# Low-pass conv block, rotary attention and top-two mixture-of-experts on image tokens

A Trainium2 kernel in raw Bass, and a series of changes to it. Each change is traced through the code, then its result is given.

The kernel runs four phases over 4096 tokens held as 32 tiles of 128: a conv block with a low-pass product, an attention block, top-two routing, and an expert feed-forward. Each phase opens its own stack of SBUF and PSUM buffers and one block in which the five engines run separate programs, ordered only by counting semaphores. Many semaphores are preset to `RING` = 2, so that `made(n)` means step n has been produced and `freed(n)` means the ring slot of step n - 2 has been consumed. The first two phases work on quads of four tiles. In the expert phase Pool gathers token rows into `xt` (`XR` slots), TensorE, ScalarE and VectorE form the expert products, and Pool scatters `y` (`YR` slots) with an add into `out`, counting completions on four `scattered` semaphores.

## The inputs

The reference program's inputs, by name, type and shape:

~~~text
x: float32 [16, 16, 16, 192]
L0_conv_W1: float32 [48, 192]
L0_conv_b1: float32 [48]
L0_conv_W2: float32 [192, 48]
L0_conv_b2: float32 [192]
L1_attn_Wq: float32 [192, 192]
L1_attn_bq: float32 [192]
L1_attn_Wk: float32 [192, 16]
L1_attn_bk: float32 [16]
L1_attn_Wv: float32 [192, 16]
L1_attn_bv: float32 [16]
L1_ffn_gate_w: float32 [8, 192]
L1_ffn_gate_bank: float32 [8, 192, 384]
L1_ffn_up_bank: float32 [8, 192, 384]
L1_ffn_down_bank: float32 [8, 384, 192]
~~~

## The kernel

This version passes the check below. Parts that the changes do not touch are left out, as marked.

~~~python
from contextlib import ExitStack
import concourse.bass as bass
from concourse import mybir
F32 = mybir.dt.float32
F32R = mybir.dt.float32r
I32 = mybir.dt.int32
ALU = mybir.AluOpType
ACT = mybir.ActivationFunctionType
AX = mybir.AxisListType
P = 128
IMAGES, SIDE, C = 16, 16, 192
SEQ = SIDE * SIDE
TOKENS = IMAGES * SEQ
DH = 48
DP = 64
CB = C - P
HEADS, HD = 12, 16
QW = C + 3 * HD
KC, VC = C, C + 2 * HD
EXPERTS, HID = 8, 384
TILES = TOKENS // P
QT = 4
QUADS = TILES // QT
HT, HR = 2, 4
LAG = 3
LAG_OUT = LAG + 1
RING = 2
XR = 12
AHEAD = XR - 2
YR = XR
SR = PADS = 4
TILES_USED = 2 * TOKENS // P + EXPERTS - 1
TILES_MAX = -(-TILES_USED // XR) * XR
GC = C + CB
ROW = GC + 8
EPS = 1e-5
SCALE = HD ** -0.5
def quad(i, s):
    return RING * i + s
def turned(i, r):
    return i + r // RING, r % RING
def made(n):
    return n + 1 + RING
def freed(n):
    return n + 1
def bcast(ap, axis, n):
    v = ap.unsqueeze(axis)
    shape = list(v.shape)
    shape[axis] = n
    return v.broadcast_to(shape)
def program(nc, x, xT, w1, w2, lowpass, wqkv, cos, sin, gate, wgu, down, tri, ident, iotas, ytab, out):
    rows = nc.dram_tensor("rows", [TOKENS + P, ROW], F32)
    x_tiles = x.rearrange("(t p) c -> p t c", p=P)
    row_tiles = rows[0:TOKENS, :].rearrange("(t p) c -> p t c", p=P)
    with ExitStack() as whole:
        def keep(name, shape, dt=F32):
            return whole.enter_context(nc.sbuf_tensor(name, shape, dt))
        wa_hi = keep("wa_hi", [P, EXPERTS, 2 * HID], F32R)
        wa_lo = keep("wa_lo", [P, EXPERTS, 2 * HID], F32R)
        wb_hi = keep("wb_hi", [P, EXPERTS, 2 * HID], F32R)
        wb_lo = keep("wb_lo", [P, EXPERTS, 2 * HID], F32R)
        wd = keep("wd", [P, EXPERTS, 3, 2, C], F32R)
        eye = keep("eye", [P, P])
        idx_map = keep("idx_map", [P, TILES_MAX, 2], I32)
        tile_exp = keep("tile_exp", [P, TILES_MAX], I32)
        switch = keep("switch", [P, TILES_MAX], I32)
        xs = keep("xs", [P, TILES, C])
        shift, rstd = keep("shift", [P, TILES]), keep("rstd", [P, TILES])
        lg = keep("lg", [P, TILES, EXPERTS])
        wqa, wqb = keep("wqa", [P, QW]), keep("wqb", [CB + 1, QW])
        ga, gb = keep("ga", [P, EXPERTS]), keep("gb", [CB, EXPERTS])
        cos_t, sin_t = keep("cos_t", [P, QT, 24]), keep("sin_t", [P, QT, 24])
        tables = [(dst[:, 2 * h:2 * h + 2, :], src.rearrange("(h p) d -> p h d", p=P))
                  for dst, src in ((cos_t, cos), (sin_t, sin)) for h in range(2)]
        later = [(wqa[:], wqkv[0:P, :]), (wqb[:], wqkv[P:C + 1, :]), (ga[:], gate[0:P, :]),
                 (gb[:], gate[P:C, :])] + tables
        down_in = whole.enter_context(nc.semaphore("down_in"))
        conv_phase(nc, xs, shift, rstd, x_tiles, xT, w1, w2, lowpass, wgu, wa_hi, wa_lo, wb_hi, wb_lo, ytab, eye, ident,
                   later, down, wd, down_in)
        attention_phase(nc, xs, shift, rstd, eye, wqa, wqb, cos_t, sin_t, ga, gb, rows, row_tiles, wd, down_in, lg, out)
        scattered = [whole.enter_context(nc.semaphore(f"scattered{s}")) for s in range(SR)]
        routing_phase(nc, lg, tri, iotas, row_tiles, idx_map, tile_exp, switch, out, scattered)
        expert_phase(nc, eye, rows, out, wa_hi, wa_lo, wb_hi, wb_lo, wd, idx_map, tile_exp, switch, scattered)
class Scope:
    def __init__(self, nc, stack, phase):
        self.nc, self.stack, self.phase = nc, stack, phase
    def sb(self, name, shape, dt=F32):
        return self.stack.enter_context(self.nc.sbuf_tensor(f"{self.phase}_{name}", shape, dt))
    def ps(self, name, shape):
        return self.stack.enter_context(self.nc.psum_tensor(f"{self.phase}_{name}", shape, F32))
    def sem(self, name):
        return self.stack.enter_context(self.nc.semaphore(f"{self.phase}_{name}"))
def conv_phase(nc, xs, shift, rstd, x_tiles, xT, w1, w2, lowpass, wgu, wa_hi, wa_lo, wb_hi, wb_lo, ytab, eye, ident,
               later, down, wd, down_in):
    with ExitStack() as stack:
# ... lines 96 to 129 left out
        with nc.Block() as block:
            @block.sync
            def _(sp):
                sp.wait_ge(wide, 2)
                sp.dma_start(w1a[:, 0:DH], w1[0:P, :]).then_inc(w1_in, 16)
                sp.dma_start(w1b[:, 0:DH], w1[P:C + 1, :]).then_inc(w1_in, 16)
                def load(i, s):
                    q = quad(i, s)
                    sp.wait_ge(w1_done, freed(q))
                    sp.dma_start(xta[:, s, :], xT[0:P, bass.ts(q, QT * P)]).then_inc(xt_in[s], 16)
                    sp.dma_start(xtb[0:CB, s, :], xT[P:C, bass.ts(q, QT * P)]).then_inc(xt_in[s], 16)
                def load_rows(i, s):
                    at = bass.ts(quad(i, s), QT)
                    sp.dma_start(xs[:, at, :], x_tiles[:, at, :]).then_inc(x_in[s], 16)
                def load_weights(i, s):
                    q = quad(i, s)
                    sp.wait_ge(lo_done, freed(q))
                    sp.wait_ge(lob_done, freed(q))
                    sp.dma_start(stage[:, s, 0], wgu[0:P, q, :]).then_inc(stage_in[s], 16)
                    for k in range(2):
                        sp.dma_start(stage[k * CB:(k + 1) * CB, s, 1], wgu[P:C, q, :]).then_inc(stage_in[s], 16)
                load(0, 0)
                load(0, 1)
                sp.dma_start(lp[:], lowpass.rearrange("(h p) s -> p h s", p=P)).then_inc(consts_in, 16)
                sp.wait_ge(w2_filled, 1)
                sp.dma_start(w2s[0:DH + 1, :], w2).then_inc(consts_in, 16)
                sp.dma_start(w2s[DP:DP + DH + 1, :], w2).then_inc(consts_in, 16)
                sp.dma_start(y_bias[:], ytab).then_inc(consts_in, 16)
                sp.dma_start(eye[:], ident).then_inc(consts_in, 16)
                load_rows(0, 0)
                load_rows(0, 1)
# ... lines 161 to 167 left out
                for dst, src in later:
                    sp.dma_start(dst, src).then_inc(later_in, 16)
                for e in range(EXPERTS):
                    sp.dma_start(wd[:, e, :, 1, :].bitcast(F32),
                                 down[e].rearrange("(k p) c -> p k c", p=P)).then_inc(down_in, 16)
                sp.wait_ge(later_in, 16 * len(later))
            @block.tensor
            def _(pe):
# ... lines 176 to 180 left out
                def in_product(i, s):
                    q = quad(i, s)
                    pe.wait_ge(xt_in[s], 32 * i + 32)
                    pe.wait_ge(gelu_done, freed(q))
                    for t in range(QT):
                        at = ps_w1[:, s, t * P:(t + 1) * P]
                        nc.tensor.matmul(at, xta[:, s, bass.ts(t, P)], w1a[:], start=True, stop=False)
                        last = nc.tensor.matmul(at, xtb[:, s, bass.ts(t, P)], w1b[:], start=False, stop=True)
                    last.then_inc(w1_done, 1)
                def lowpass_product(i, s):
                    q = quad(i, s)
                    pe.wait_ge(g_lo_done, made(q))
                    pe.wait_ge(abs_done, freed(q))
                    for h in range(2):
                        hi, lo = (v[:, s, h].rearrange("p m d -> p (m d)") for v in (g_hi, g_lo))
                        nc.tensor.matmul(ps_f[:, s, 0:SEQ], hi, lp_hi[:, h, :], start=(h == 0), stop=False)
                        nc.tensor.matmul(ps_f[:, s, 0:SEQ], hi, lp_lo[:, h, :], start=False, stop=False)
                        last = nc.tensor.matmul(ps_f[:, s, 0:SEQ], lo, lp_hi[:, h, :], start=False, stop=(h == 1))
                    last.then_inc(fft_done, 1)
# ... lines 200 to 226 left out
            def _(act):
# ... lines 228 to 232 left out
                nc.scalar.activation(lp_hi[:], lp[:], ACT.Copy)
                nc.scalar.activation(w2_hi[:], w2s[:], ACT.Copy).then_inc(const_hi_done, 1)
                def gelu(i, s):
                    q = quad(i, s)
# ... lines 237 to 242 left out
                    act.wait_ge(g_made, q + 1)
                    nc.scalar.activation(g_hi[:, s], g[:, s], ACT.Copy).then_inc(gelu_done, 1)
                def magnitude(i, s):
                    q = quad(i, s)
# ... lines 247 to 254 left out
                def split(i, s):
                    act.wait_ge(stage_in[s], 48 * i + 48)
                    nc.scalar.activation(wa_hi[:, quad(i, s), :], stage[:, s, 0], ACT.Copy)
                    nc.scalar.activation(wb_hi[:, quad(i, s), :], stage[:, s, 1], ACT.Copy).then_inc(hi_done, 1)
                gelu(0, 0)
                gelu(0, 1)
# ... lines 261 to 282 left out
                def split(i, s):
                    q = quad(i, s)
                    pool.wait_ge(hi_done, made(q))
                    pool.sem_inc(pool_turn, 1)
                    nc.gpsimd.tensor_tensor(wa_lo[:, q, :], stage[:, s, 0], wa_hi[:, q, :].bitcast(F32),
                                            ALU.subtract).then_inc(lo_done, 1)
                def deviation(i, s):
                    row_deviation(nc, pool, quad(i, s), s, mv, vtmp, minus, half, shift, rstd, mv_done, eps_done,
                                  pow_done, mean_done, dev_done, pool_turn)
# ... lines 292 to 302 left out
            def _(dve):
                nc.vector.memset(w1a[:], 0.0).then_inc(wide, 1)
                nc.vector.memset(w1b[:], 0.0).then_inc(wide, 1)
                nc.vector.memset(xtb[CB:CB + 1, :, :], 1.0).then_inc(bias_row, 1)
                nc.vector.memset(w2s[:], 0.0).then_inc(w2_filled, 1)
                dve.sem_inc(added, RING)
# ... lines 309 to 327 left out
                def g_low(i, s):
                    q = quad(i, s)
                    dve.wait_ge(gelu_done, made(q))
                    dve.wait_ge(fft_done, freed(q))
                    nc.vector.tensor_tensor(g_lo[:, s], g[:, s], g_hi[:, s].bitcast(F32),
                                            ALU.subtract).then_inc(g_lo_done, 1)
                def yt_low(i, s):
                    q = quad(i, s)
                    dve.wait_ge(abs_done, made(q))
                    dve.wait_ge(w2_done, freed(q))
                    for m in range(2):
                        b, o = slice(DP * m, DP * (m + 1)), slice(DP * (1 - m), DP * (2 - m))
                        ins = nc.vector.tensor_tensor(yt_hl[o, s, m, :], yt[b, s], yt_hl[b, s, m, :].bitcast(F32),
                                                      ALU.subtract)
                    ins.then_inc(yt_lo_done, 1)
                def split(i, s):
                    q = quad(i, s)
                    dve.wait_ge(hi_done, made(q))
                    nc.vector.tensor_tensor(wb_lo[:, q, :], stage[:, s, 1], wb_hi[:, q, :].bitcast(F32),
                                            ALU.subtract).then_inc(lob_done, 1)
# ... lines 348 to 364 left out
                finish(last, 1)
def row_statistics(nc, dve, q, s, xs, stats, mv, written, stats_done, mv_done, pow_done, mean_done, dve_turn):
    dve.wait_ge(written, made(q))
    dve.sem_inc(dve_turn, 1)
# ... lines 369 to 377 left out
    ins.then_inc(mv_done, 1)
def row_deviation(nc, pool, q, s, mv, vtmp, minus, half, shift, rstd, mv_done, eps_done, pow_done, mean_done,
                  dev_done, pool_turn):
    pool.wait_ge(mv_done, made(q))
# ... lines 382 to 391 left out
    nc.gpsimd.tensor_tensor(shift[:, bass.ts(q, QT)], minus[:, s, :], rstd[:, bass.ts(q, QT)],
                            ALU.mult).then_inc(dev_done, 1)
def normalise(nc, q, xs, shift, rstd, dst):
    for t in range(QT):
        at = QT * q + t
        ins = nc.vector.tensor_scalar(dst[:, t, :], xs[:, at, :], rstd[:, bass.ds(at, 1)],
                                      shift[:, bass.ds(at, 1)], ALU.mult, ALU.add)
    return ins
def normalise_on_scalar(nc, q, xs, shift, rstd, dst):
    for t in range(QT):
        at = QT * q + t
        ins = nc.scalar.activation(dst[:, t, :], xs[:, at, :], ACT.Identity, bias=shift[:, bass.ds(at, 1)],
                                   scale=rstd[:, bass.ds(at, 1)])
    return ins
def transposes(nc, src, eye, bank_a, bank_b):
    for t in range(QT):
        nc.tensor.transpose(bank_a[:, bass.ts(t, P)], src[:, t, 0:P], eye[:])
        ins = nc.tensor.transpose(bank_b[0:CB, bass.ts(t, P)], src[:, t, P:C], eye[:])
    return ins
def attention_phase(nc, xs, shift, rstd, eye, wqa, wqb, cos_t, sin_t, ga, gb, rows, row_tiles, wd, down_in, lg, out):
    with ExitStack() as stack:
        a = Scope(nc, stack, "attn")
        xn, xr = a.sb("xn", [P, RING, QT, C]), a.sb("xr", [P, RING, QT, C])
        xa, xb = a.sb("xa", [P, RING, QT * P]), a.sb("xb", [CB + 1, RING, QT * P])
        ra, rb = a.sb("ra", [P, QT * P]), a.sb("rb", [CB, QT * P])
        qkv = a.sb("qkv", [P, RING, QT, QW])
        ka, kb, kr = a.sb("ka", [P, QT, 24]), a.sb("kb", [P, QT, 24]), a.sb("kr", [P, QT, 24])
        kc, kd, kk = a.sb("kc", [P, QT, HD]), a.sb("kd", [P, QT, HD]), a.sb("kk", [P, RING, QT, HD])
        prod = a.sb("prod", [P, QT, HEADS, HD])
        score, diff = a.sb("score", [P, RING, QT * HEADS]), a.sb("diff", [P, RING, QT * HEADS])
        ex, den = a.sb("ex", [P, RING, QT * HEADS]), a.sb("den", [P, RING, QT * HEADS])
        rec, wt = a.sb("rec", [P, RING, QT * HEADS]), a.sb("wt", [P, RING, QT * HEADS])
        stats, mv = a.sb("stats", [P, RING, QT, 6]), a.sb("mv", [P, RING, QT, 2])
        vtmp, half = a.sb("vtmp", [P, RING, QT]), a.sb("half", [P, 1])
        minus = a.sb("minus", [P, RING, QT])
        zero = a.sb("zero", [P, ROW])
        ps_a, ps_b = a.ps("ps_a", [P, 512]), a.ps("ps_b", [CB, 512])
        ps_ra, ps_rb = a.ps("ps_ra", [P, 512]), a.ps("ps_rb", [CB, 512])
        ps_q = a.ps("ps_q", [P, RING, 2, 512])
        ps_lg = slice(2 * QW, 2 * QW + QT * EXPERTS)
        stored, filled, bias_row = a.sem("stored"), a.sem("filled"), a.sem("bias_row")
        xn_done, tr_done, ev_done = a.sem("xn_done"), a.sem("tr_done"), a.sem("ev_done")
        qkv_done, cp_done, kk_done = a.sem("qkv_done"), a.sem("cp_done"), a.sem("kk_done")
        rope_step = a.sem("rope_step")
        prod_done, score_done, diff_done = a.sem("prod_done"), a.sem("score_done"), a.sem("diff_done")
        ex_done, den_done, rec_done, wt_done = a.sem("ex_done"), a.sem("den_done"), a.sem("rec_done"), a.sem("wt_done")
        pv_done, res_done = a.sem("pv_done"), a.sem("res_done")
# ... lines 439 to 447 left out
        with nc.Block() as block:
            @block.sync
            def _(sp):
                for s in range(RING):
                    sp.sem_inc(rows_out[s], 32)
                sp.wait_ge(filled, 2)
                sp.dma_start(rows[TOKENS:TOKENS + P, :], zero[:]).then_inc(stored, 16)
                def store(i, s):
                    q = quad(i, s)
                    sp.wait_ge(xr_done, made(q))
                    sp.dma_start(row_tiles[:, bass.ts(q, QT), 0:C], xr[:, s]).then_inc(rows_out[s], 16)
                    sp.dma_start(row_tiles[:, bass.ts(q, QT), C:GC], xr[:, s, :, P:C]).then_inc(rows_out[s], 16)
                    sp.wait_ge(res_done, made(q))
                    sp.dma_start(out_tiles[:, bass.ts(q, QT), :], xs[:, bass.ts(q, QT), :]).then_inc(base_out[s], 16)
                with sp.Fori(0, QUADS // RING) as i:
                    for s in range(RING):
# ... lines 464 to 469 left out
            def _(pe):
# ... lines 471 to 474 left out
                def turn(i, s):
                    q = quad(i, s)
                    pe.wait_ge(xn_done, made(q))
                    pe.wait_ge(ev_done, q + RING)
                    transposes(nc, xn[:, s], eye, ps_a, ps_b).then_inc(tr_done, 1)
                def turn_route(i, s):
                    q = quad(i, s)
                    pe.wait_ge(xr_done, made(q))
                    pe.wait_ge(rev_done, q + RING)
                    transposes(nc, xr[:, s], eye, ps_ra, ps_rb).then_inc(rtr_done, 1)
                def products(i, s, project=True, route=True):
                    q = quad(i, s)
                    pe.wait_ge(cp_done, freed(q))
                    if project:
                        pe.wait_ge(ev_done, made(q))
                        for t in range(QT):
                            at = ps_q[:, s, t // 2, (t % 2) * QW:(t % 2 + 1) * QW]
                            nc.tensor.matmul(at, xa[:, s, bass.ts(t, P)], wqa[:], start=True, stop=False)
                            ins = nc.tensor.matmul(at, xb[:, s, bass.ts(t, P)], wqb[:], start=False, stop=True)
                    if route:
                        pe.wait_ge(rev_done, made(q - LAG_OUT))
                        for t in range(QT):
                            at = ps_q[:, s, 0, ps_lg.start + t * EXPERTS:ps_lg.start + (t + 1) * EXPERTS]
                            nc.tensor.matmul(at, ra[:, bass.ts(t, P)], ga[:], start=True, stop=False)
                            ins = nc.tensor.matmul(at, rb[:, bass.ts(t, P)], gb[:], start=False, stop=True)
                    ins.then_inc(qkv_done, 1)
                turn(0, 0)
                for n in range(QUADS + LAG_OUT):
                    products(*turned(0, n), project=n < QUADS, route=n >= LAG_OUT)
                    if n + 1 < QUADS:
                        turn(*turned(0, n + 1))
                    if 0 <= n - LAG < QUADS:
                        turn_route(*turned(0, n - LAG))
            @block.scalar
            def _(act):
# ... lines 510 to 514 left out
                def out_of_psum(i, s):
                    q = quad(i, s)
                    act.wait_ge(tr_done, made(q))
                    act.wait_ge(qkv_done, freed(q))
                    nc.scalar.activation(xa[:, s, :], ps_a[:], ACT.Copy)
                    nc.scalar.activation(xb[0:CB, s, :], ps_b[:], ACT.Copy).then_inc(ev_done, 1)
                def route_out_of_psum(i, s):
                    q = quad(i, s)
                    act.wait_ge(rtr_done, made(q))
                    nc.scalar.activation(ra[:], ps_ra[:], ACT.Copy)
                    nc.scalar.activation(rb[:], ps_rb[:], ACT.Copy).then_inc(rev_done, 1)
                def copy_products(i, s, project=True, route=True):
                    q = quad(i, s)
                    act.wait_ge(qkv_done, made(q))
                    if project:
                        act.wait_ge(prod_done, freed(q))
                        act.wait_ge(res_done, freed(q))
                        for h in range(2):
                            ins = nc.scalar.activation(qkv[:, s, 2 * h:2 * h + 2, :],
                                                       ps_q[:, s, h, 0:2 * QW].rearrange("p (t c) -> p t c", t=2), ACT.Copy)
                    if route:
                        ins = nc.scalar.activation(lg[:, bass.ts(q - LAG_OUT, QT), :],
                                                   ps_q[:, s, 0, ps_lg].rearrange("p (t e) -> p t e", t=QT), ACT.Copy)
                    ins.then_inc(cp_done, 1)
                def exponential(i, s):
                    q = quad(i, s)
                    act.wait_ge(diff_done, made(q))
                    nc.scalar.activation(ex[:, s], diff[:, s], ACT.Exp, scale=SCALE).then_inc(ex_done, 1)
                def split(e):
                    nc.scalar.activation(wd[:, e, :, 0, :], wd[:, e, :, 1, :].bitcast(F32), ACT.Copy).then_inc(hi_done, 1)
                def norm_route(i, s):
                    q = quad(i, s)
                    act.wait_ge(rows_out[s], 32 * i + 32)
                    act.wait_ge(rtr_done, freed(q))
                    act.wait_ge(dev_done, made(q))
                    normalise_on_scalar(nc, q, xs, shift, rstd, xr[:, s]).then_inc(xr_done, 1)
                out_of_psum(0, 0)
                act.wait_ge(down_in, 16 * EXPERTS)
                for e in range(EXPERTS):
                    split(e)
# ... lines 555 to 565 left out
            def _(pool):
# ... lines 567 to 571 left out
                def rotate_key(i, s):
# ... lines 573 to 576 left out
                    nc.gpsimd.tensor_tensor(ka[:], qkv[:, s, :, KC:KC + 24], cos_t[:], ALU.mult)
                    nc.gpsimd.tensor_tensor(kb[:], qkv[:, s, :, KC + 8:KC + 32], sin_t[:], ALU.mult).then_inc(rope_step, 1)
                    pool.wait_ge(rope_step, 3 * q + 1)
                    nc.gpsimd.tensor_tensor(kr[:], ka[:], kb[:], ALU.add).then_inc(rope_step, 1)
                    pool.wait_ge(rope_step, 3 * q + 2)
                    nc.gpsimd.tensor_tensor(kc[:], kr[:, :, 0:HD], cos_t[:, :, 0:HD], ALU.mult)
                    nc.gpsimd.tensor_tensor(kd[:], kr[:, :, 8:8 + HD], sin_t[:, :, 0:HD], ALU.mult).then_inc(rope_step, 1)
                    pool.wait_ge(rope_step, 3 * q + 3)
                    nc.gpsimd.tensor_tensor(kk[:, s], kc[:], kd[:], ALU.subtract).then_inc(kk_done, 1)
                def split(e):
                    pool.wait_ge(hi_done, e + 1)
                    pool.sem_inc(pool_turn, 1)
                    low = wd[:, e, :, 1, :]
                    nc.gpsimd.tensor_tensor(low, low.bitcast(F32), wd[:, e, :, 0, :].bitcast(F32), ALU.subtract)
# ... lines 591 to 601 left out
                def deviation(i, s):
                    row_deviation(nc, pool, quad(i, s), s, mv, vtmp, minus, half, shift, rstd, mv_done, eps_done,
                                  pow_done, mean_done, dev_done, pool_turn)
# ... lines 605 to 617 left out
            def _(dve):
                nc.vector.memset(xb[CB:CB + 1, :, :], 1.0).then_inc(bias_row, 1)
                for c in (xn_done, prod_done, score_done, diff_done, den_done, rec_done, wt_done, res_done,
                          stats_done, mv_done):
                    dve.sem_inc(c, RING)
                def norm(i, s):
                    q = quad(i, s)
                    dve.wait_ge(tr_done, freed(q))
                    normalise(nc, q, xs, shift, rstd, xn[:, s]).then_inc(xn_done, 1)
                def scores(i, s):
                    q = quad(i, s)
# ... lines 629 to 640 left out
                def weights(i, s):
                    q = quad(i, s)
                    dve.wait_ge(ex_done, made(q))
                    nc.vector.tensor_scalar(den[:, s], ex[:, s], float(HEADS), None, ALU.mult).then_inc(den_done, 1)
                    dve.wait_ge(den_done, made(q))
                    nc.vector.reciprocal(rec[:, s], den[:, s]).then_inc(rec_done, 1)
                    dve.wait_ge(rec_done, made(q))
                    dve.wait_ge(pv_done, freed(q))
                    nc.vector.tensor_tensor(wt[:, s], den[:, s], rec[:, s], ALU.mult).then_inc(wt_done, 1)
                def residual(i, s):
                    q = quad(i, s)
                    dve.wait_ge(pv_done, made(q))
                    at = xs[:, bass.ts(q, QT), :]
                    nc.vector.tensor_tensor(at, at, qkv[:, s, :, 0:C], ALU.add).then_inc(res_done, 1)
                    row_statistics(nc, dve, q, s, xs, stats, mv, res_done, stats_done, mv_done, pow_done, mean_done, dve_turn)
# ... lines 656 to 674 left out
def routing_phase(nc, lg, tri, iotas, row_tiles, idx_map, tile_exp, switch, out, scattered):
    E, T = EXPERTS, TILES
    with ExitStack() as stack:
# ... lines 678 to 710 left out
        with nc.Block() as block:
            @block.sync
            def _(sp):
                sp.dma_start(desc[:], iotas[1]).then_inc(desc_in, 16)
                for dst, src in consts:
                    sp.dma_start(dst[:], src).then_inc(consts_in, 16)
                sp.wait_ge(gates_done, 1)
                sp.dma_start(row_tiles[:, :, GC:ROW], gates[:]).then_inc(gates_out, 16)
                sp.wait_ge(gates_out, 16)
            @block.gpsimd
            def _(pool):
                nc.gpsimd.memset(ones[:], 1.0).then_inc(filled, 1)
                nc.gpsimd.memset(zero[:], 0.0).then_inc(filled, 1)
                pool.wait_ge(filled, 2)
                for k in range(PADS):
                    at = TOKENS + k * P
                    nc.gpsimd.dma_start(out[at:at + P, :], zero[:]).then_inc(scattered[k], 16)
                for k in range(PADS):
                    pool.wait_ge(scattered[k], 16)
            @block.scalar
            def _(act):
                act.wait_ge(diff_done, 1)
                nc.scalar.activation(pr[:], lg[:], ACT.Exp).then_inc(ex_done, 1)
                act.wait_ge(consts_in, 16 * len(consts))
                def token_at(i, s):
                    q = HR * i + s
                    act.wait_ge(hot_done, q + 1)
                    for k in range(2):
                        for t in range(HT):
                            ins = nc.scalar.activation(hot_a[:, s, k, t, :], hot_j[:, s, k, t, :], ACT.Copy,
                                                       scale=idp[:, k, bass.ds(HT * q + t, 1)])
                    ins.then_inc(hot_a_done, 1)
# ... lines 743 to 746 left out
            def _(pe):
# ... lines 748 to 752 left out
                nc.tensor.matmul(ps_p[:, 0:T * E], trit[:], flat, start=True, stop=True)
                nc.tensor.matmul(ps_t[:, 0:T * E], ones[:], flat, start=True, stop=True).then_inc(counted, 1)
                for q in range(TILES // HT):
                    s = q % HR
# ... lines 757 to 763 left out
            def _(dve):
                count = [0]
                def then(ins):
                    ins.then_inc(chain, 1)
                    count[0] += 1
                    dve.wait_ge(chain, count[0])
                tt2, ts = nc.vector.tensor_tensor, nc.vector.tensor_scalar
                def reduce(dst, src, op):
                    then(nc.vector.tensor_reduce(dst, src, AX.X, op))
                def over(ap):
                    return bcast(ap, 2, E)
                mx, sm, rs, p1, f1, p2, f2, dn, rd, g1, g2 = (red[:, k, :] for k in range(11))
                reduce(mx, lg[:], ALU.max)
                tt2(lg[:], lg[:], over(mx), ALU.subtract).then_inc(diff_done, 1)
                dve.wait_ge(ex_done, 1)
                reduce(sm, pr[:], ALU.add)
# ... lines 780 to 801 left out
                then(tt2(tmp2[:], m2[:], over(g2), ALU.mult))
                tt2(gates[:], tmp[:], tmp2[:], ALU.add).then_inc(gates_done, 1)
                dve.wait_ge(counted, 1)
                dve.wait_ge(consts_in, 16 * len(consts))
# ... lines 806 to 828 left out
                def hot(i, s):
                    q = HR * i + s
                    dve.wait_ge(map_done, q + 1)
                    keys = keyb[:, :, :, bass.ts(q, HT)]
                    tt2(hot_b[:, s], bcast(bcast(io[:], 1, HT), 1, 2), bcast(keys[:, 1], 3, P), ALU.is_equal)
                    tt2(hot_j[:, s], bcast(bcast(io[:, 0:TILES_MAX], 1, HT), 1, 2), bcast(keys[:, 0], 3, TILES_MAX),
                        ALU.is_equal).then_inc(hot_done, 1)
# ... lines 836 to 843 left out
                ts(switch[:], e_d[:], 16.0, None, ALU.mult)
                dve.wait_ge(map_done, TILES // HT + HR)
                then(nc.vector.tensor_copy(slot_v[:], ps_m[:, 0:TILES_MAX]))
                ts(slot_t[:], slot_v[:], 0.0, no_row[:, 0:1], ALU.is_equal, ALU.mult)
# ... lines 848 to 850 left out
def expert_phase(nc, eye, rows, out, wa_hi, wa_lo, wb_hi, wb_lo, wd, idx_map, tile_exp, switch, scattered):
    with ExitStack() as stack:
# ... lines 853 to 870 left out
        N = TILES_MAX
        REST = TILES_USED - (N - XR)
        with nc.Block() as block:
            @block.gpsimd
            def _(pool):
                def gather(j):
                    slot = j % XR
                    nc.gpsimd.indirect_dma_start(
                        xt[:, slot, :], None, rows.ap(),
                        bass.IndirectOffsetOnAxis(ap=idx_map[:, j, 0:1], axis=0)).then_inc(gathered[slot], 16)
                def scatter(j):
                    pool.wait_ge(y_done, made(j))
                    pool.wait_ge(clear, j + 1)
                    nc.gpsimd.indirect_dma_start(
                        out, bass.IndirectOffsetOnAxis(ap=idx_map[:, j, 1:2], axis=0),
                        y[:, j % YR, :], None, compute_op=ALU.add).then_inc(scattered[j % SR], 16)
                for j in range(AHEAD):
                    gather(j)
                for j in range(TILES_USED):
                    scatter(j)
                    if j + AHEAD < TILES_USED:
                        gather(j + AHEAD)
            @block.tensor
            def _(pe):
                for c in (xt_done, gate_done, up_done, ht_done, y_mm):
                    pe.sem_inc(c, RING)
                def expert(i, r):
                    return pe.value_load(tile_exp[0:1, bass.ds(XR * i + r, 1)]) % EXPERTS
                def turn_x(i, r):
                    j, n, slot = XR * i + r, i + r // XR, r % XR
                    pe.wait_ge(gathered[slot], 16 * n + 16)
                    nc.tensor.transpose(ps_x[:, 0:P], xt[:, slot, 0:P], eye[:])
                    nc.tensor.transpose(ps_x[:, P:2 * P], xt[:, slot, P:GC], eye[:]).then_inc(xt_done, 1)
                def product(r, e, dst, col, done):
                    s = r % RING
                    at = dst[:, s, 0:HID]
# ... lines 907 to 911 left out
                    nc.tensor.matmul(at, hb, wb_hi[:, e, w], start=False, stop=False)
                    nc.tensor.matmul(at, hb, wb_lo[:, e, w], start=False, stop=True).then_inc(done, 1)
                def turn_h(i, r):
                    j, s = XR * i + r, r % RING
                    pe.wait_ge(hid_done, made(j))
                    pe.wait_ge(h_lo_done, j + RING)
                    for k in range(3):
                        ins = nc.tensor.transpose(ps_h[:, bass.ts(k, P)], hid[:, s, bass.ts(k, P)], eye[:])
                    ins.then_inc(ht_done, 1)
                def down_product(r, e):
                    s = r % RING
                    both, first = ps_y[:, s, 0:2 * C], ps_y[:, s, 0:C]
                    for k in range(3):
                        hi, lo = h_hi[:, s, bass.ts(k, P)], h_lo[:, s, bass.ts(k, P)]
                        halves = wd[:, bass.ds(e, 1), k].rearrange("p e h c -> p (e h c)")
                        high = wd[:, bass.ds(e, 1), k, 0].rearrange("p e c -> p (e c)")
                        if k == 2:
                            nc.tensor.matmul(first, lo, high, start=False, stop=False)
                        ins = nc.tensor.matmul(both, hi, halves, start=(k == 0), stop=(k == 2))
                        if k < 2:
                            nc.tensor.matmul(first, lo, high, start=False, stop=False)
                    ins.then_inc(y_mm, 1)
                def gate_product(i, r, e):
                    pe.wait_ge(x_lob_done, made(XR * i + r))
                    product(r, e, ps_g, 0, gate_done)
                def up_product(r, e):
                    product(r, e, ps_u, HID, up_done)
                def steps(i, first, last, more=True):
                    e = {first: expert(i, first)}
                    for r in range(first, last):
                        gate_product(i, r, e[r])
                        if more or r + 1 < last:
                            turn_x(i, r + 1)
                        turn_h(i, r - 1)
                        up_product(r, e[r])
                        if r - 2 < first:
                            e[r - 2] = expert(i, r - 2)
                        if r + 1 < last:
                            e[r + 1] = expert(i, r + 1)
                        down_product(r - 2, e[r - 2])
                    return e
                turn_x(0, 0)
                for r in range(2):
                    e = expert(0, r)
                    gate_product(0, r, e)
                    turn_x(0, r + 1)
                    if r:
                        turn_h(0, r - 1)
                    up_product(r, e)
                with pe.Fori(0, N // XR - 1) as i:
                    steps(i, 2, XR + 2)
                n = N // XR - 1
# ... lines 964 to 969 left out
            def _(act):
                for c in (x_hi_done, silu_done, h_hi_done, weighed):
                    act.sem_inc(c, RING)
                def x_high(i, r):
                    j, s = XR * i + r, r % RING
                    act.wait_ge(xt_done, made(j))
                    nc.scalar.activation(x_hi[:, s, :], ps_x[:, 0:2 * P], ACT.Copy).then_inc(x_hi_done, 1)
                def silu(i, r):
                    j, s = XR * i + r, r % RING
                    act.wait_ge(gate_done, made(j))
                    nc.scalar.activation(sg[:, s, :], ps_g[:, s, 0:HID], ACT.Silu).then_inc(silu_done, 1)
                def h_high(i, r):
                    j, s = XR * i + r, r % RING
                    act.wait_ge(ht_done, made(j))
                    nc.scalar.activation(h_hi[:, s, :], ps_h[:, 0:HID], ACT.Copy).then_inc(h_hi_done, 1)
                def weigh(i, r):
                    j, slot, s = XR * i + r, r % XR, r % RING
                    e = act.value_load(tile_exp[0:1, bass.ds(j, 1)]) % EXPERTS
                    act.wait_ge(y_mm, made(j))
                    nc.scalar.activation(yy[:, s].rearrange("p h c -> p (h c)"), ps_y[:, s, 0:2 * C], ACT.Copy,
                                         scale=xt[:, slot, bass.ds(GC + e, 1)]).then_inc(weighed, 1)
                x_high(0, 0)
                x_high(0, 1)
                silu(0, 0)
                x_high(0, 2)
                h_high(0, 0)
                silu(0, 1)
                for r in range(2, XR + 2):
                    x_high(0, r + 1)
                    h_high(0, r - 1)
                    silu(0, r)
# ... lines 1001 to 1017 left out
            def _(dve):
# ... lines 1019 to 1026 left out
                def x_low(i, r):
                    j, s = XR * i + r, r % RING
                    dve.wait_ge(x_hi_done, made(j))
                    nc.vector.tensor_tensor(x_lo[:, s, :], ps_x[:, 0:P], x_hi[:, s, 0:P].bitcast(F32),
                                            ALU.subtract).then_inc(x_lo_done, 1)
                    b = x_hi[CB:P, s, P:2 * P]
                    nc.vector.tensor_tensor(b, ps_x[CB:P, P:2 * P], b.bitcast(F32), ALU.subtract).then_inc(x_lob_done, 1)
                def hidden(i, r):
                    j, s = XR * i + r, r % RING
                    dve.wait_ge(silu_done, made(j))
                    dve.wait_ge(up_done, made(j))
                    nc.vector.tensor_tensor(hid[:, s, :], ps_u[:, s, 0:HID], sg[:, s, :], ALU.mult).then_inc(hid_done, 1)
                def h_low(i, r):
                    j, s = XR * i + r, r % RING
                    dve.wait_ge(h_hi_done, made(j))
                    nc.vector.tensor_tensor(h_lo[:, s, :], ps_h[:, 0:HID], h_hi[:, s, :].bitcast(F32),
                                            ALU.subtract).then_inc(h_lo_done, 1)
                def add_parts(i, r, wait=True):
                    j, s = XR * i + r, r % RING
                    if wait:
                        dve.wait_ge(scattered[r % SR], 16 * (XR // SR * i + (r - YR) // SR) + 32)
                    dve.wait_ge(weighed, made(j))
                    nc.vector.tensor_tensor(y[:, r % YR, :], yy[:, s, 0], yy[:, s, 1], ALU.add).then_inc(y_done, 1)
                x_low(0, 0)
                x_low(0, 1)
                hidden(0, 0)
                x_low(0, 2)
                h_low(0, 0)
                hidden(0, 1)
                for r in range(2, XR + 2):
                    x_low(0, r + 1)
                    h_low(0, r - 1)
                    hidden(0, r)
                    add_parts(0, r - 2, wait=r - 2 >= YR)
                with dve.Fori(1, N // XR - 1) as i:
                    for r in range(2, XR + 2):
# ... lines 1063 to 1076 left out
            def _(sp):
                def landed(j):
                    sp.wait_ge(scattered[j % SR], 16 * (j // SR) + 32)
                def landed_if_switched(j):
                    moved = sp.value_load(may_meet[0:1, j + 1:j + 2], min_val=0, max_val=16)
                    sp.wait_ge(scattered[j % SR], moved + 16 * (j // SR) + 16)
                sp.dma_start(top[:], idx_map[P - 1:P, :, :]).then_inc(top_in, 16)
                sp.sem_inc(clear, 1)
# ... lines 1085 to 1092 left out
def kernel(**inputs):
# ... lines 1094 to 1112 left out
    iotas = [
        rep(np.arange(P)),
        rep(np.tile(EXPERTS - np.arange(EXPERTS), TILES)),
        rep(np.tile((np.arange(TILES) > 0), EXPERTS)),
        np.stack([token, token], 1),
        (TOKENS + 1 + p[:, None]).astype(f),
        (TOKENS + 1 + P * (np.arange(TILES_MAX) % PADS)[None, :] + p[:, None]).astype(f),
    ]
    ytab = np.zeros((P, 1), f)
    ytab[[DH, DP + DH]] = 1.0
    rows = lambda *v: np.ascontiguousarray(np.concatenate(v, 0))
    wk, bk = get["L1_attn_Wk"], get["L1_attn_bk"]
    wqkv = rows(np.concatenate([get["L1_attn_Wq"], wk, wk, get["L1_attn_Wv"]], 1),
                np.concatenate([get["L1_attn_bq"], bk, bk, get["L1_attn_bv"]])[None, :])
    arrays = {
        "x": np.ascontiguousarray(x),
        "xT": np.ascontiguousarray(x.T),
        "w1": rows(get["L0_conv_W1"].T, get["L0_conv_b1"][None, :]),
        "w2": rows(get["L0_conv_W2"].T, get["L0_conv_b2"][None, :]),
        "lowpass": low.astype(f),
        "wqkv": wqkv,
        "cos": np.concatenate([cos, cos, cos], 1),
        "sin": np.concatenate([-sin, sin, -sin], 1),
        "gate": np.ascontiguousarray(get["L1_ffn_gate_w"].T),
        "wgu": np.ascontiguousarray(np.concatenate([get["L1_ffn_gate_bank"], get["L1_ffn_up_bank"]], 2).transpose(1, 0, 2)),
        "down": np.ascontiguousarray(get["L1_ffn_down_bank"]),
        "tri": np.triu(np.ones((P, P), f), 1),
        "ident": np.eye(P, dtype=f),
        **{f"iota{k}": v for k, v in enumerate(iotas)},
        "ytab": ytab,
    }
    nc = bacc.Bacc("TRN2", target_bir_lowering=False, num_devices=1)
    ap = {k: nc.dram_tensor(f"in_{k}", v.shape, mb.dt.from_np(v.dtype), kind="ExternalInput").ap()
          for k, v in arrays.items()}
    out = nc.dram_tensor("out_0", (TOKENS + PADS * P, C), mb.dt.float32, kind="ExternalOutput").ap()
# ... lines 1148 to 1152 left out
~~~

## The check

Each version is built for the chip and then run in the instruction-level simulator with its race detector on. The run must end, and the outputs must be finite and agree with the reference within bounds. A version can fail by a data race (a PSUM bank conflict among them), a semaphore race, a deadlock, NaN or inf, wrong values, a read of memory that it has not written, or a refusal by the build. The simulator fills memory that was never written with NaN and refuses most reads of bytes that still belong to an earlier tile.

## Change 1, to the kernel above

~~~diff
--- before.py
+++ after.py
@@ -68,16 +68,15 @@
         shift, rstd = keep("shift", [P, TILES]), keep("rstd", [P, TILES])
         lg = keep("lg", [P, TILES, EXPERTS])
         wqa, wqb = keep("wqa", [P, QW]), keep("wqb", [CB + 1, QW])
-        ga, gb = keep("ga", [P, EXPERTS]), keep("gb", [CB, EXPERTS])
+        gates = keep("gates", [P, 6 * EXPERTS])
         cos_t, sin_t = keep("cos_t", [P, QT, 24]), keep("sin_t", [P, QT, 24])
         tables = [(dst[:, 2 * h:2 * h + 2, :], src.rearrange("(h p) d -> p h d", p=P))
                   for dst, src in ((cos_t, cos), (sin_t, sin)) for h in range(2)]
-        later = [(wqa[:], wqkv[0:P, :]), (wqb[:], wqkv[P:C + 1, :]), (ga[:], gate[0:P, :]),
-                 (gb[:], gate[P:C, :])] + tables
+        later = [(wqa[:], wqkv[0:P, :]), (wqb[:], wqkv[P:C + 1, :]), (gates[:], gate)] + tables
         down_in = whole.enter_context(nc.semaphore("down_in"))
         conv_phase(nc, xs, shift, rstd, x_tiles, xT, w1, w2, lowpass, wgu, wa_hi, wa_lo, wb_hi, wb_lo, ytab, eye, ident,
                    later, down, wd, down_in)
-        attention_phase(nc, xs, shift, rstd, eye, wqa, wqb, cos_t, sin_t, ga, gb, rows, row_tiles, wd, down_in, lg, out)
+        attention_phase(nc, xs, shift, rstd, eye, wqa, wqb, cos_t, sin_t, gates, rows, row_tiles, wd, down_in, lg, out)
         scattered = [whole.enter_context(nc.semaphore(f"scattered{s}")) for s in range(SR)]
         routing_phase(nc, lg, tri, iotas, row_tiles, idx_map, tile_exp, switch, out, scattered)
         expert_phase(nc, eye, rows, out, wa_hi, wa_lo, wb_hi, wb_lo, wd, idx_map, tile_exp, switch, scattered)
@@ -408,12 +407,12 @@
         nc.tensor.transpose(bank_a[:, bass.ts(t, P)], src[:, t, 0:P], eye[:])
         ins = nc.tensor.transpose(bank_b[0:CB, bass.ts(t, P)], src[:, t, P:C], eye[:])
     return ins
-def attention_phase(nc, xs, shift, rstd, eye, wqa, wqb, cos_t, sin_t, ga, gb, rows, row_tiles, wd, down_in, lg, out):
+def attention_phase(nc, xs, shift, rstd, eye, wqa, wqb, cos_t, sin_t, gates, rows, row_tiles, wd, down_in, lg, out):
     with ExitStack() as stack:
         a = Scope(nc, stack, "attn")
         xn, xr = a.sb("xn", [P, RING, QT, C]), a.sb("xr", [P, RING, QT, C])
         xa, xb = a.sb("xa", [P, RING, QT * P]), a.sb("xb", [CB + 1, RING, QT * P])
-        ra, rb = a.sb("ra", [P, QT * P]), a.sb("rb", [CB, QT * P])
+        ra = a.sb("ra", [P, 6 * P])
         qkv = a.sb("qkv", [P, RING, QT, QW])
         ka, kb, kr = a.sb("ka", [P, QT, 24]), a.sb("kb", [P, QT, 24]), a.sb("kr", [P, QT, 24])
         kc, kd, kk = a.sb("kc", [P, QT, HD]), a.sb("kd", [P, QT, HD]), a.sb("kk", [P, RING, QT, HD])
@@ -426,7 +425,7 @@
         minus = a.sb("minus", [P, RING, QT])
         zero = a.sb("zero", [P, ROW])
         ps_a, ps_b = a.ps("ps_a", [P, 512]), a.ps("ps_b", [CB, 512])
-        ps_ra, ps_rb = a.ps("ps_ra", [P, 512]), a.ps("ps_rb", [CB, 512])
+        ps_ra, ps_rb = a.ps("ps_ra", [P, 512]), a.ps("ps_rb", [P, 512])
         ps_q = a.ps("ps_q", [P, RING, 2, 512])
         ps_lg = slice(2 * QW, 2 * QW + QT * EXPERTS)
         stored, filled, bias_row = a.sem("stored"), a.sem("filled"), a.sem("bias_row")
@@ -481,7 +480,11 @@
                     q = quad(i, s)
                     pe.wait_ge(xr_done, made(q))
                     pe.wait_ge(rev_done, q + RING)
-                    transposes(nc, xr[:, s], eye, ps_ra, ps_rb).then_inc(rtr_done, 1)
+                    flat = xr[:, s].rearrange("p t c -> p (t c)")
+                    for k in range(6):
+                        bank = ps_ra[:, bass.ts(k, P)] if k < 4 else ps_rb[:, bass.ts(k - 4, P)]
+                        ins = nc.tensor.transpose(bank, flat[:, bass.ts(k, P)], eye[:])
+                    ins.then_inc(rtr_done, 1)
                 def products(i, s, project=True, route=True):
                     q = quad(i, s)
                     pe.wait_ge(cp_done, freed(q))
@@ -493,10 +496,11 @@
                             ins = nc.tensor.matmul(at, xb[:, s, bass.ts(t, P)], wqb[:], start=False, stop=True)
                     if route:
                         pe.wait_ge(rev_done, made(q - LAG_OUT))
-                        for t in range(QT):
-                            at = ps_q[:, s, 0, ps_lg.start + t * EXPERTS:ps_lg.start + (t + 1) * EXPERTS]
-                            nc.tensor.matmul(at, ra[:, bass.ts(t, P)], ga[:], start=True, stop=False)
-                            ins = nc.tensor.matmul(at, rb[:, bass.ts(t, P)], gb[:], start=False, stop=True)
+                        for h in range(2):
+                            pair = ps_q[:, s, 0, bass.ds(ps_lg.start + 2 * h * EXPERTS, 2 * EXPERTS)]
+                            for k in range(3):
+                                ins = nc.tensor.matmul(pair, ra[:, bass.ts(3 * h + k, P)], gates[:, bass.ts(k, 2 * EXPERTS)],
+                                                       start=(k == 0), stop=(k == 2))
                     ins.then_inc(qkv_done, 1)
                 turn(0, 0)
                 for n in range(QUADS + LAG_OUT):
@@ -521,8 +525,8 @@
                 def route_out_of_psum(i, s):
                     q = quad(i, s)
                     act.wait_ge(rtr_done, made(q))
-                    nc.scalar.activation(ra[:], ps_ra[:], ACT.Copy)
-                    nc.scalar.activation(rb[:], ps_rb[:], ACT.Copy).then_inc(rev_done, 1)
+                    nc.scalar.activation(ra[:, 0:4 * P], ps_ra[:], ACT.Copy)
+                    nc.scalar.activation(ra[:, 4 * P:6 * P], ps_rb[:, 0:2 * P], ACT.Copy).then_inc(rev_done, 1)
                 def copy_products(i, s, project=True, route=True):
                     q = quad(i, s)
                     act.wait_ge(qkv_done, made(q))
@@ -1124,6 +1128,8 @@
     wk, bk = get["L1_attn_Wk"], get["L1_attn_bk"]
     wqkv = rows(np.concatenate([get["L1_attn_Wq"], wk, wk, get["L1_attn_Wv"]], 1),
                 np.concatenate([get["L1_attn_bq"], bk, bk, get["L1_attn_bv"]])[None, :])
+    gate_w = get["L1_ffn_gate_w"].T
+    none, blank = np.zeros((CB, EXPERTS), f), np.zeros((P, EXPERTS), f)
     arrays = {
         "x": np.ascontiguousarray(x),
         "xT": np.ascontiguousarray(x.T),
@@ -1133,7 +1139,9 @@
         "wqkv": wqkv,
         "cos": np.concatenate([cos, cos, cos], 1),
         "sin": np.concatenate([-sin, sin, -sin], 1),
-        "gate": np.ascontiguousarray(get["L1_ffn_gate_w"].T),
+        "gate": np.concatenate([gate_w[0:P], blank,
+                                rows(gate_w[P:C], none), rows(none, gate_w[0:CB]),
+                                blank, gate_w[CB:C]], 1),
         "wgu": np.ascontiguousarray(np.concatenate([get["L1_ffn_gate_bank"], get["L1_ffn_up_bank"]], 2).transpose(1, 0, 2)),
         "down": np.ascontiguousarray(get["L1_ffn_down_bank"]),
         "tri": np.triu(np.ones((P, P), f), 1),
~~~

The change packs the route logits: six full-width transposes of flattened `xr` fill one `ra`, and three matmuls per pair of token tiles use a zero-padded `gates` in place of `ga` and `gb`. Two things are to be checked: whether each 16-column block of `gates` matches the tile and channels on `ra`'s partitions, and whether `rtr_done` and `rev_done` still cover every bank and column written and read.

Flattened `xr` has 4 x 192 = 768 columns, six blocks of 128. Blocks 0 to 2 hold tile 0 channels 0-127; tile 0 channels 128-191 then tile 1 channels 0-63; tile 1 channels 64-191. Blocks 3 to 5 repeat this for tiles 2 and 3. The blocks of `gates` put `blank` or `none` wherever a partition belongs to the other tile, so each `pair` holds two tiles' 8 logits, at columns 480 and 496 of the bank. Each three-matmul group stops before the next starts, and the projections have stopped too, so no `start` clears an open sum.

`rtr_done` rides on the sixth transpose, and the Trainium skill's TensorE page says matmuls complete in program order. The copies read 512 columns of `ps_ra` and 256 of `ps_rb`, exactly those written, and fill all 768 of `ra`. `rev_done` on the second copy gates both the matmuls and, at `q + RING`, the next transposes. Quad q's route matmuls run at n = q + 4, ahead of `turn_route` for q + 1, so `ra` is consumed before it is refilled.

Verdict: it passes the check.

Result: the version passed the check.

## Change 2, to the kernel above

~~~diff
--- before.py
+++ after.py
@@ -25,9 +25,9 @@
 LAG = 3
 LAG_OUT = LAG + 1
 RING = 2
-XR = 12
+XR = 18
 AHEAD = XR - 2
-YR = XR
+YR = XR // 2
 SR = PADS = 4
 TILES_USED = 2 * TOKENS // P + EXPERTS - 1
 TILES_MAX = -(-TILES_USED // XR) * XR
@@ -1044,7 +1044,7 @@
                 def add_parts(i, r, wait=True):
                     j, s = XR * i + r, r % RING
                     if wait:
-                        dve.wait_ge(scattered[r % SR], 16 * (XR // SR * i + (r - YR) // SR) + 32)
+                        dve.wait_ge(scattered[(r - YR) % SR], 16 * (XR * i + r - YR) // SR + 32)
                     dve.wait_ge(weighed, made(j))
                     nc.vector.tensor_tensor(y[:, r % YR, :], yy[:, s, 0], yy[:, s, 1], ALU.add).then_inc(y_done, 1)
                 x_low(0, 0)
~~~

The change raises `XR` to 18, makes the `y` ring half as long, and rewrites the semaphore index and threshold that `add_parts` waits on. Two things are to be checked: whether `scattered[(r - YR) % SR]` is, in every iteration `i`, the semaphore that `scatter` increments for tile `j - YR`, and whether the threshold is reached only after that scatter has landed and without deadlock.

A pad DMA first puts 16 on each of the four semaphores, and `scatter(m)` adds 16 to `scattered[m % SR]`, leaving 16 * (m // 4) + 32. Tile j = 18i + r must wait for m = j - 9. In iteration 0 the index `(r - YR) % SR` is m % 4. In iteration 1 it is not, because 18 leaves a remainder of 2: tile 18 waits on `scattered[3]` while scatter 9 raises `scattered[1]`.

The threshold `16 * (XR * i + r - YR) // SR + 32` groups as 4m + 32. Tile 9 asks for 32, exactly scatter 0. Tile 10 asks `scattered[1]` for 36, but scatters 1, 5 and 9 complete it at 32, 48 and 64. The Trainium skill's DMA page has 16 engines add 1 each, and only a full count tells what landed. The value 36 lies inside scatter 5's increments, and scatter 9, whose `y` is made by the add before this wait, can be adding too. Tile 5 precedes tile 10, so nothing deadlocks, but the wait is tied to no one scatter. This is met in iteration 0, before the wrong index.

Verdict: it fails with a semaphore race.

Result: the version failed with a semaphore race.

~~~text
SemaphoreRace: DVE (I-7064) waits for semaphore $172 scattered1 >= 36, which can be met by Pool (I-2679) (incremented it to 32), Pool (I-2711) (incremented it to 48) and also by Pool (I-2679) (incremented it to 32), Pool (I-2711) (incremented it to 48), Pool (I-2743) (incremented it to 64): on hardware the wait may pass after either.
~~~

## Change 3, to the kernel above

~~~diff
--- before.py
+++ after.py
@@ -25,9 +25,9 @@
 LAG = 3
 LAG_OUT = LAG + 1
 RING = 2
-XR = 12
+XR = 24
 AHEAD = XR - 2
-YR = XR
+YR = XR // 2
 SR = PADS = 4
 TILES_USED = 2 * TOKENS // P + EXPERTS - 1
 TILES_MAX = -(-TILES_USED // XR) * XR
@@ -64,20 +64,23 @@
         idx_map = keep("idx_map", [P, TILES_MAX, 2], I32)
         tile_exp = keep("tile_exp", [P, TILES_MAX], I32)
         switch = keep("switch", [P, TILES_MAX], I32)
-        xs = keep("xs", [P, TILES, C])
-        shift, rstd = keep("shift", [P, TILES]), keep("rstd", [P, TILES])
         lg = keep("lg", [P, TILES, EXPERTS])
-        wqa, wqb = keep("wqa", [P, QW]), keep("wqb", [CB + 1, QW])
-        ga, gb = keep("ga", [P, EXPERTS]), keep("gb", [CB, EXPERTS])
-        cos_t, sin_t = keep("cos_t", [P, QT, 24]), keep("sin_t", [P, QT, 24])
-        tables = [(dst[:, 2 * h:2 * h + 2, :], src.rearrange("(h p) d -> p h d", p=P))
-                  for dst, src in ((cos_t, cos), (sin_t, sin)) for h in range(2)]
-        later = [(wqa[:], wqkv[0:P, :]), (wqb[:], wqkv[P:C + 1, :]), (ga[:], gate[0:P, :]),
-                 (gb[:], gate[P:C, :])] + tables
-        down_in = whole.enter_context(nc.semaphore("down_in"))
-        conv_phase(nc, xs, shift, rstd, x_tiles, xT, w1, w2, lowpass, wgu, wa_hi, wa_lo, wb_hi, wb_lo, ytab, eye, ident,
-                   later, down, wd, down_in)
-        attention_phase(nc, xs, shift, rstd, eye, wqa, wqb, cos_t, sin_t, ga, gb, rows, row_tiles, wd, down_in, lg, out)
+        with ExitStack() as middle:
+            def hold(name, shape, dt=F32):
+                return middle.enter_context(nc.sbuf_tensor(name, shape, dt))
+            xs = hold("xs", [P, TILES, C])
+            shift, rstd = hold("shift", [P, TILES]), hold("rstd", [P, TILES])
+            wqa, wqb = hold("wqa", [P, QW]), hold("wqb", [CB + 1, QW])
+            ga, gb = hold("ga", [P, EXPERTS]), hold("gb", [CB, EXPERTS])
+            cos_t, sin_t = hold("cos_t", [P, QT, 24]), hold("sin_t", [P, QT, 24])
+            tables = [(dst[:, 2 * h:2 * h + 2, :], src.rearrange("(h p) d -> p h d", p=P))
+                      for dst, src in ((cos_t, cos), (sin_t, sin)) for h in range(2)]
+            later = [(wqa[:], wqkv[0:P, :]), (wqb[:], wqkv[P:C + 1, :]), (ga[:], gate[0:P, :]),
+                     (gb[:], gate[P:C, :])] + tables
+            down_in = middle.enter_context(nc.semaphore("down_in"))
+            conv_phase(nc, xs, shift, rstd, x_tiles, xT, w1, w2, lowpass, wgu, wa_hi, wa_lo, wb_hi, wb_lo, ytab, eye, ident,
+                       later, down, wd, down_in)
+            attention_phase(nc, xs, shift, rstd, eye, wqa, wqb, cos_t, sin_t, ga, gb, rows, row_tiles, wd, down_in, lg, out)
         scattered = [whole.enter_context(nc.semaphore(f"scattered{s}")) for s in range(SR)]
         routing_phase(nc, lg, tri, iotas, row_tiles, idx_map, tile_exp, switch, out, scattered)
         expert_phase(nc, eye, rows, out, wa_hi, wa_lo, wb_hi, wb_lo, wd, idx_map, tile_exp, switch, scattered)
@@ -1044,7 +1047,7 @@
                 def add_parts(i, r, wait=True):
                     j, s = XR * i + r, r % RING
                     if wait:
-                        dve.wait_ge(scattered[r % SR], 16 * (XR // SR * i + (r - YR) // SR) + 32)
+                        dve.wait_ge(scattered[(r - YR) % SR], 16 * (XR * i + r - YR) // SR + 32)
                     dve.wait_ge(weighed, made(j))
                     nc.vector.tensor_tensor(y[:, r % YR, :], yy[:, s, 0], yy[:, s, 1], ALU.add).then_inc(y_done, 1)
                 x_low(0, 0)
~~~

The change doubles `XR`, keeps `YR` at 12, scopes `xs`, the attention weights and `down_in` to a `middle` stack closed before routing, and rewrites the wait in `add_parts`. Two things are to be checked: whether the new index and threshold on `scattered` guarantee that scatter `j - YR` has landed without deadlock, and whether every access to the `middle` buffers has finished before their bytes are reused.

The pads leave each semaphore at 16, and `scatter(m)` adds 16 to `scattered[m % SR]`, so it completes at 16 * (m // 4) + 32. Tile j = 24i + r needs m = j - 12; 24 and 12 are multiples of 4, so `(r - YR) % SR` names the right semaphore. The threshold `16 * (XR * i + r - YR) // SR + 32` multiplies before it divides and gives 4m + 32. Tile 12 asks for 32, scatter 0's count. Tile 13 asks `scattered[1]` for 36, while scatters 1, 5 and 9 complete it at 32, 48 and 64. Sixteen DMA engines add 1 each, so 36 falls part-way through scatter 5. The `y` of tile 9 is also made before this wait, so scatter 9 can add to the same count. No deadlock follows, but no single scatter satisfies the wait: its order is a race.

The `middle` buffers are passed only to `conv_phase` and `attention_phase`, and `lg`, `eye` and `wd`, used later, stay in `whole`. The wait in `add_parts` is a race whatever the release of `middle`.

Verdict: it fails with a semaphore race.

Result: the version failed with a semaphore race.

~~~text
SemaphoreRace: DVE (I-8186) waits for semaphore $172 scattered1 >= 36, which can be met by Pool (I-2697) (incremented it to 32), Pool (I-2729) (incremented it to 48) and also by Pool (I-2697) (incremented it to 32), Pool (I-2729) (incremented it to 48), Pool (I-2761) (incremented it to 64): on hardware the wait may pass after either.
~~~

## Change 4, on top of change 1

~~~diff
--- before.py
+++ after.py
@@ -26,7 +26,8 @@
 LAG_OUT = LAG + 1
 RING = 2
 XR = 12
-AHEAD = XR - 2
+AHEAD = 7
+AT_ONCE = 3
 YR = XR
 SR = PADS = 4
 TILES_USED = 2 * TOKENS // P + EXPERTS - 1
@@ -889,6 +890,8 @@
                         out, bass.IndirectOffsetOnAxis(ap=idx_map[:, j, 1:2], axis=0),
                         y[:, j % YR, :], None, compute_op=ALU.add).then_inc(scattered[j % SR], 16)
                 for j in range(AHEAD):
+                    if j >= AT_ONCE:
+                        pool.wait_ge(xt_done, made(j - AT_ONCE))
                     gather(j)
                 for j in range(TILES_USED):
                     scatter(j)
@@ -954,7 +957,12 @@
                             e[r + 1] = expert(i, r + 1)
                         down_product(r - 2, e[r - 2])
                     return e
+                def keep_busy(n):
+                    for _ in range(n):
+                        nc.tensor.matmul(ps_g[:, 0, 0:HID], wa_hi[:, 0, 0:P], wa_hi[:, 0, 0:HID], start=True, stop=True)
+                keep_busy(11)
                 turn_x(0, 0)
+                keep_busy(4)
                 for r in range(2):
                     e = expert(0, r)
                     gate_product(0, r, e)
@@ -992,6 +1000,7 @@
                     act.wait_ge(y_mm, made(j))
                     nc.scalar.activation(yy[:, s].rearrange("p h c -> p (h c)"), ps_y[:, s, 0:2 * C], ACT.Copy,
                                          scale=xt[:, slot, bass.ds(GC + e, 1)]).then_inc(weighed, 1)
+                nc.scalar.activation(sg[:, 0, 0:1], eye[:, 0:1], ACT.Silu)
                 x_high(0, 0)
                 x_high(0, 1)
                 silu(0, 0)
~~~

The change cuts `AHEAD` to 7, paces the first gathers by `xt_done`, adds `keep_busy` matmuls into `ps_g`, and issues an early one-column `Silu` into `sg`. Two things are to be checked: whether `turn_x` can always raise `xt_done` to the awaited `made(j - AT_ONCE)` without needing a gather still held back, and whether the extra writes to `ps_g` and `sg` are ordered before every real use.

TensorE presets `xt_done` to 2 and each `turn_x` adds 1, so `made(j - AT_ONCE)` means `turn_x` of tile j - 3 is done. Gathers 0 to 2 are unheld; gathers 3 to 6 await turns 0 to 3. Turn 3 needs gather 3, which turn 0 released, and the products ahead of it use tiles 0 to 2. Later, `scatter(j)` awaits tile j's add, which needs turns up to j + 3, while gather j + 6 is already issued. Gather j + 7 reuses the slot of tile j - 5, weighed before that add. No circle forms.

`keep_busy` queues fifteen self-closed matmuls ahead of `gate_product(0, 0, e)`. The Trainium skill's TensorE page has matmuls complete in program order, so all finish before `gate_done` reaches 3, which `silu(0, 0)` awaits. `product` refills slot 0 for tile 2 over tile 0's sums, so leftovers there are overwritten. The early `Silu` raises no semaphore, but `x_high(0, 0)` after it raises `x_hi_done`, which `gate_done` follows through `x_lob_done`; `silu(0, 0)` awaits that `gate_done` before it rewrites all of `sg` slot 0, and `hidden` awaits its `silu_done`. Neither addition has a wait of its own for the phase before, and nor have the first gathers, which the passing kernel also starts at once.

Verdict: it passes the check.

Result: the version passed the check.
